# A change to a kernel

A Trainium2 kernel in Tile for eight cores. Each change is traced through the code before it is run; then its result is given, and at the end why.

## The kernel

This version passes the check below.

~~~python
from concourse import mybir
from concourse.masks import make_identity
FP = mybir.dt.float32
BF = mybir.dt.bfloat16
ACTF = mybir.ActivationFunctionType
ALU = mybir.AluOpType
AX = mybir.AxisListType
H = 16
NQ = 28
W = H * NQ
NT = 12
TL = 93
SHIFT = 40.0
SCALE = 128.0 ** -0.5
EPS = 1e-5
def input_shard_spec():
    c = ("core_a", "core_b", "hbm")
    return {"x": (c, None, None), "ctx_2048": (c, None, None)}
class K:
    def __init__(self, tc, ins, outs):
        self.tc, self.nc, self.ins, self.out = tc, tc.nc, ins, outs[0]
    def w(self, name):
        return self.ins["L0_xattn_" + name]
    def load(self):
        nc, cp, ins = self.nc, self.const, self.ins
        self.x_in = cp.tile([56, 256], BF, name="x_in")
        nc.sync.dma_start(out=self.x_in[:], in_=ins["x"][0])
        ctx = ins["ctx_2048"][0]
        self.ctx = cp.tile([128, NT, 256], BF, name="ctx")
        nc.vector.memset(self.ctx[0:1, NT - 1, :], 0.0)
        nc.scalar.dma_start(out=self.ctx[:, 0:11, :], in_=ctx[0:1408, :].rearrange("(p i) d -> p i d", i=11))
        nc.scalar.dma_start(out=self.ctx[1:81, 11, :], in_=ctx[1408:1488, :])
        nc.scalar.dma_start(out=self.ctx[81:93, 11, :], in_=ctx[1488:1500, :])
        self.vec = {}
        rows = {
            "a": [("ln1_scale", 2), ("ln1_offset", 2), ("bq1", 16)],
            "b": [("bk1", 16), ("bias_k1", 16), ("bv1", 16), ("bo1", 2)],
            "c": [("ln2_scale", 2), ("ln2_offset", 2), ("bq2", 16), ("bk2", 16), ("bias_k2", 16), ("bv2", 16), ("bo2", 2)],
            "d": [("ln_mlp_scale", 2), ("ln_mlp_offset", 2), ("b_fc1", 8), ("b_fc2", 2)],
        }
        self.rowt = {}
        def vecs(grp):
            n = sum(r for _, r in rows[grp])
            t = cp.tile([n, 128], BF, name="vr_" + grp)
            o = 0
            for nm, r in rows[grp]:
                src = self.w(nm)
                if nm.startswith("bias"):
                    s = src[0, 0]
                else:
                    s = src.rearrange("(r p) -> r p", p=128)
                nc.gpsimd.dma_start(out=t[o:o + r, :], in_=s)
                o += r
            self.rowt[grp] = (t, n)
        def brow(L):
            bv = cp.tile([1, 2048], BF, name=f"bvr{L}")
            bb = cp.tile([1, 2048], BF, name=f"bbr{L}")
            nc.gpsimd.dma_start(out=bv[:], in_=self.w(f"bv{L}")[None, :])
            nc.gpsimd.dma_start(out=bb[:], in_=self.w(f"bias_v{L}")[0].rearrange("a h k -> a (h k)"))
            return bv, bb
        self.rows = rows
        vecs("a")
        vecs("b")
        self.br = {1: brow(1)}
        self.wt = {}
        def wqk(nm, half):
            t = cp.tile([128, 2, 1024], BF, name=f"{nm}_{half}")
            nc.sync.dma_start(out=t[:], in_=self.w(nm).rearrange("(a p) n -> p a n", p=128)[:, :, half * 1024:(half + 1) * 1024])
            self.wt[nm, half] = t
        def wo(nm):
            t = cp.tile([128, H, 256], BF, name=nm)
            nc.sync.dma_start(out=t[:], in_=self.w(nm).rearrange("(h p) n -> p h n", p=128))
            self.wt[nm] = t
        wqk("wk1", 0)
        wqk("wq1", 0)
        wqk("wk1", 1)
        wqk("wq1", 1)
        for half in range(2):
            wqk("wk2", half)
        for half in range(2):
            wqk("wv1", half)
        wo("wo1")
        for half in range(2):
            wqk("wq2", half)
        for half in range(2):
            wqk("wv2", half)
        wo("wo2")
        vecs("c")
        self.br[2] = brow(2)
        vecs("d")
        t = cp.tile([128, 2, 1024], BF, name="w_fc1")
        nc.sync.dma_start(out=t[:], in_=self.w("w_fc1").rearrange("(a p) n -> p a n", p=128))
        self.wt["w_fc1"] = t
        t = cp.tile([128, 8, 256], BF, name="w_fc2")
        nc.sync.dma_start(out=t[:], in_=self.w("w_fc2").rearrange("(h p) n -> p h n", p=128))
        self.wt["w_fc2"] = t
    def consts(self):
        nc, cp = self.nc, self.const
        self.idb = cp.tile([128, 128], BF, name="idb")
        make_identity(nc, self.idb[:])
        self.idf = cp.tile([128, 128], FP, name="idf")
        nc.vector.tensor_copy(self.idf[:], self.idb[:])
        self.ones = cp.tile([128, 128], BF, name="ones")
        nc.vector.memset(self.ones[:], 1.0)
        self.avg = cp.tile([128, 128], FP, name="avg")
        nc.vector.memset(self.avg[:], 1.0 / 256.0)
        self.e0 = cp.tile([128, TL], BF, name="e0")
        nc.vector.memset(self.e0[:], 0.0)
        nc.vector.memset(self.e0[:, 0:1], 1.0)
        self.shift = cp.tile([128, 1], FP, name="shift")
        nc.vector.memset(self.shift[:], -SHIFT)
        self.eps = cp.tile([128, 1], FP, name="eps")
        nc.vector.memset(self.eps[:], EPS)
        self.bvd = {}
        for L in (1, 2):
            t = cp.tile([TL, 2048], BF, name=f"bvd{L}")
            nc.gpsimd.memset(t[:], 0.0)
            self.bvd[L] = t
    def vec_cols(self, grp):
        nc = self.nc
        t, n = self.rowt[grp]
        ps = self.pp.tile([128, 128], BF, name="pj", tag="pj")
        nc.tensor.transpose(ps[:, 0:n], t[:], self.idb[0:n, 0:n])
        c = self.const.tile([128, n], FP, name="vc_" + grp)
        nc.vector.tensor_copy(c[:], ps[:, 0:n])
        o = 0
        for nm, r in self.rows[grp]:
            self.vec[nm] = c[:, o:o + r]
            o += r
    def kb(self, L):
        nc = self.nc
        t = self.const.tile([128, H], FP, name=f"kb{L}")
        nc.vector.tensor_sub(t[:], self.vec[f"bias_k{L}"], self.vec[f"bk{L}"])
        self.vec[f"kb{L}"] = t
        t = self.const.tile([128, H], BF, name=f"bvb{L}")
        nc.vector.tensor_copy(t[:], self.vec[f"bv{L}"])
        self.vec[f"bvb{L}"] = t
        bv, bb = self.br[L]
        nc.gpsimd.tensor_sub(self.bvd[L][0:1, :], bb[:], bv[:])
    def copy(self, eng, o, i):
        if eng == "a":
            self.nc.scalar.copy(o, i)
        else:
            self.nc.vector.tensor_copy(o, i)
    def ctx_transposes(self):
        nc = self.nc
        self.ctxT = [self.const.tile([128, NT, 128], BF, name=f"ctxT{d}") for d in range(2)]
        k = 0
        for i0 in range(0, NT, 4):
            for d in range(2):
                ps = self.pp.tile([128, 4, 128], BF, name="pj", tag="pj")
                for j in range(4):
                    i = i0 + j
                    n = TL if i == NT - 1 else 128
                    nc.tensor.transpose(ps[:, j, 0:n], self.ctx[0:n, i, d * 128:(d + 1) * 128], self.idb[0:n, 0:n])
                e = "av"[k % 2]
                k += 1
                if i0 == 8:
                    self.copy(e, self.ctxT[d][:, 8:11, :], ps[:, 0:3, :])
                    self.copy(e, self.ctxT[d][:, 11, 0:TL], ps[:, 3, 0:TL])
                else:
                    self.copy(e, self.ctxT[d][:, i0:i0 + 4, :], ps[:])
    def wk_alloc(self, L):
        self.wkT = getattr(self, "wkT", {})
        for half in range(2):
            self.wkT[L, half] = self.const.tile([128, 8, 256], BF, name=f"wkT{L}_{half}")
    def wk_group(self, L, hp, eng):
        nc = self.nc
        half, h0 = hp // 4, (hp % 4) * 2
        wk = self.wt[f"wk{L}", half]
        ps = self.pp.tile([128, 2, 2, 128], BF, name="pj", tag="pj")
        for j in range(2):
            for d in range(2):
                nc.tensor.transpose(ps[:, j, d, :], wk[:, d, (h0 + j) * 128:(h0 + j + 1) * 128], self.idb[:])
        self.copy(eng, self.wkT[L, half][:, h0:h0 + 2, :], ps[:].rearrange("p a b c -> p a (b c)"))
    def wout(self, nm, h):
        return self.wt[nm][:, h, :]
    def wcol(self, nm, d, h):
        return self.wt[nm, h // 8][:, d, (h % 8) * 128:(h % 8 + 1) * 128]
    def bo_eff(self, L):
        nc = self.nc
        ps = self.pp.tile([128, 2], FP, name="pj", tag="pj")
        for h in range(H):
            for d in range(2):
                nc.tensor.matmul(ps[:, d:d + 1], lhsT=self.wt[f"wo{L}"][:, h, d * 128:(d + 1) * 128],
                                 rhs=self.vec[f"bvb{L}"][:, h:h + 1], start=(h == 0 and d == 0), stop=(h == H - 1),
                                 skip_group_check=True)
        t = self.const.tile([128, 2], FP, name=f"boe{L}")
        nc.vector.tensor_add(t[:], ps[:], self.vec[f"bo{L}"])
        self.vec[f"boe{L}"] = t
    def new_x(self, g):
        return self.wk.tile([128, 2, 2, NQ], FP, name=f"xs{g}", tag=f"xs{g}", bufs=2)
    def ln(self, g, xs, sc, of, hT):
        nc, wk = self.nc, self.wk
        nc.vector.tensor_mul(xs[:, :, 1, :], xs[:, :, 0, :], xs[:, :, 0, :])
        ps = self.pp.tile([128, 2, NQ], FP, name="pj", tag="pj")
        for d in range(2):
            nc.tensor.matmul(ps[:], lhsT=self.avg[:], rhs=xs[:, d, :, :], start=(d == 0), stop=(d == 1))
        st = wk.tile([128, 2, NQ], FP, name=f"st{g}", tag=f"st{g}")
        nc.vector.tensor_copy(st[:], ps[:])
        m2 = wk.tile([128, NQ], FP, name=f"m2{g}", tag=f"m2{g}")
        nc.vector.tensor_mul(m2[:], st[:, 0, :], st[:, 0, :])
        nc.vector.tensor_sub(m2[:], st[:, 1, :], m2[:])
        rs = wk.tile([128, NQ], FP, name=f"rs{g}", tag=f"rs{g}")
        nc.scalar.activation(rs[:], m2[:], ACTF.Ln, bias=self.eps[:], scale=1.0)
        nc.scalar.activation(rs[:], rs[:], ACTF.Exp, scale=-0.5)
        xc = wk.tile([128, 2, NQ], FP, name=f"xc{g}", tag=f"xc{g}")
        nc.vector.tensor_sub(xc[:], xs[:, :, 0, :], st[:, 0:1, :].to_broadcast([128, 2, NQ]))
        nc.vector.tensor_mul(xc[:], xc[:], rs[:].unsqueeze(1).to_broadcast([128, 2, NQ]))
        for d in range(2):
            nc.vector.tensor_scalar(hT[:, d, :], xc[:, d, :], self.vec[sc][:, d:d + 1], self.vec[of][:, d:d + 1],
                                    op0=ALU.mult, op1=ALU.add)
    def proj_q(self, g, L, hT, qh, qt, hp0, hp1):
        nc = self.nc
        n = hp1 - hp0
        ps = self.pp.tile([128, n, NQ], FP, name="pj", tag="pj")
        for h in range(hp0, hp1):
            for d in range(2):
                nc.tensor.matmul(ps[:, h - hp0, :], lhsT=self.wcol(f"wq{L}", d, h), rhs=hT[:, d, :],
                                 start=(d == 0), stop=(d == 1))
        nc.vector.tensor_tensor(qh[:, hp0:hp1, :], ps[:], self.vec[f"bq{L}"][:, hp0:hp1].unsqueeze(2).to_broadcast([128, n, NQ]), op=ALU.add)
        pts = [self.pp.tile([128, n, NQ], FP, name="pj", tag="pj") for _ in range(2)]
        for d in range(2):
            for h in range(hp0, hp1):
                nc.tensor.matmul(pts[d][:, h - hp0, :], lhsT=self.wkT[L, h // 8][:, h % 8, d * 128:(d + 1) * 128],
                                 rhs=qh[:, h, :], start=True, stop=True)
        self.copy("a", qt[0][:, hp0:hp1, :], pts[0][:])
        self.copy("v", qt[1][:, hp0:hp1, :], pts[1][:])
    def bias_prod(self, g, L, qh):
        t = self.wk.tile([128, H, NQ], BF, name=f"bp{g}", tag=f"bp{g}")
        self.nc.gpsimd.tensor_mul(t[:], qh[:], self.vec[f"kb{L}"][:].unsqueeze(2).to_broadcast([128, H, NQ]))
        return t
    def attend(self, g, L, qt, bp, u, hooks=None):
        nc, wk = self.nc, self.wk
        qf = [q[:].rearrange("p h q -> p (h q)") for q in qt]
        acc = None
        prev = None
        for i in range(NT):
            n = TL if i == NT - 1 else 128
            s = self.ps.tile([128, W], FP, name="s", tag="s")
            nc.tensor.matmul(s[0:n, :], lhsT=self.ctxT[0][:, i, 0:n], rhs=qf[0], start=True, stop=False)
            nc.tensor.matmul(s[0:n, :], lhsT=self.ctxT[1][:, i, 0:n], rhs=qf[1], start=False, stop=(i < NT - 1))
            if i == NT - 1:
                nc.tensor.matmul(s[0:n, :], lhsT=self.e0[:], rhs=bp[:].rearrange("p h q -> p (h q)"), start=False, stop=True)
            p = wk.tile([128, W], BF, name="p", tag="p", bufs=5) if i < NT - 1 else wk.tile([128, W], BF, name="plast", tag=f"pl{g}")
            nc.scalar.activation(p[0:n, :], s[0:n, :], ACTF.Exp, bias=self.shift[0:n, :], scale=SCALE)
            for d in range(2):
                nc.tensor.matmul(u[:, d, 0:W], lhsT=self.ctx[0:n, i, d * 128:(d + 1) * 128], rhs=p[0:n, :],
                                 start=(i == 0), stop=(i == NT - 1))
            if i == 1:
                acc = wk.tile([128, W], FP, name=f"acc{g}", tag=f"acc{g}")
                nc.vector.tensor_add(acc[:], prev[:], p[:])
            elif 1 < i < NT - 2:
                nc.vector.tensor_add(acc[:], acc[:], p[:])
            elif i == NT - 2:
                accb = wk.tile([128, W], BF, name=f"accb{g}", tag=f"accb{g}")
                nc.vector.tensor_add(accb[:], acc[:], p[:])
            prev = p
            if hooks and i in hooks:
                hooks[i]()
        return accb, prev
    def finish(self, g, L, accb, pl, u, xs):
        nc, wk = self.nc, self.wk
        us = [wk.tile([128, H, NQ], BF, name=f"us{d}", tag=f"us{d}{g}") for d in range(2)]
        self.copy("a", us[0][:].rearrange("p h q -> p (h q)"), u[:, 0, 0:W])
        self.copy("v", us[1][:].rearrange("p h q -> p (h q)"), u[:, 1, 0:W])
        lp = self.pp.tile([112, 4], FP, name="pj", tag="pj")
        for j in range(4):
            nc.tensor.matmul(lp[:, j:j + 1], lhsT=accb[:, j * 112:(j + 1) * 112], rhs=self.ones[:, 0:1], start=True, stop=False)
            nc.tensor.matmul(lp[:, j:j + 1], lhsT=pl[0:TL, j * 112:(j + 1) * 112], rhs=self.ones[0:TL, 0:1], start=False, stop=True)
        rl = wk.tile([112, 4], FP, name=f"rl{g}", tag=f"rl{g}")
        nc.vector.reciprocal(rl[:], lp[:])
        dg = wk.tile([112, 4, 112], BF, name=f"dg{g}", tag=f"dg{g}")
        nc.vector.tensor_mul(dg[:], self.idb[0:112, 0:112].unsqueeze(1).to_broadcast([112, 4, 112]),
                             rl[:].unsqueeze(2).to_broadcast([112, 4, 112]))
        rb = self.pp.tile([128, W], FP, name="pj", tag="pj")
        nc.tensor.matmul(rb[:], lhsT=self.ones[0:112, :], rhs=dg[:].rearrange("p a b -> p (a b)"), start=True, stop=True)
        rbs = wk.tile([128, H, NQ], FP, name=f"rbs{g}", tag=f"rbs{g}")
        nc.scalar.copy(rbs[:].rearrange("p h q -> p (h q)"), rb[:])
        cs = wk.tile([128, H, NQ], BF, name=f"cs{g}", tag=f"cs{g}")
        xo = self.pp.tile([128, 2, NQ], FP, name="pj", tag="pj")
        for half in range(2):
            cp = self.pp.tile([128, 8, NQ], FP, name="pj", tag="pj")
            for h in range(half * 8, half * 8 + 8):
                nc.tensor.matmul(cp[:, h % 8, :], lhsT=self.bvd[L][:, h * 128:(h + 1) * 128], rhs=pl[0:TL, h * NQ:(h + 1) * NQ], start=True, stop=False)
                for d in range(2):
                    nc.tensor.matmul(cp[:, h % 8, :], lhsT=self.wcol(f"wv{L}", d, h), rhs=us[d][:, h, :], start=False, stop=(d == 1))
            sl = slice(half * 8, half * 8 + 8)
            nc.vector.tensor_mul(cs[:, sl, :], cp[:], rbs[:, sl, :])
        for h in range(H):
            for d in range(2):
                nc.tensor.matmul(xo[:, d, :], lhsT=self.wt[f"wo{L}"][:, h, d * 128:(d + 1) * 128], rhs=cs[:, h, :],
                                 start=(h == 0 and d == 0), stop=(h == H - 1), skip_group_check=True)
        xn = self.new_x(g)
        xb = wk.tile([128, 2, NQ], FP, name=f"xb{g}", tag=f"xb{g}")
        nc.vector.tensor_add(xb[:], xs[:, :, 0, :], self.vec[f"boe{L}"][:].unsqueeze(2).to_broadcast([128, 2, NQ]))
        nc.vector.tensor_add(xn[:, :, 0, :], xo[:], xb[:])
        return xn
    def body(self):
        tc, nc = self.tc, self.nc
        nc.scalar.preload_act_table_set("natural_log_exp_and_others")
        self.load()
        self.consts()
        xps = self.pp.tile([128, 2, 56], BF, name="pj", tag="pj")
        for d in range(2):
            nc.tensor.transpose(xps[:, d, :], self.x_in[:, d * 128:(d + 1) * 128], self.idb[0:56, 0:56])
        xs = []
        for g in range(2):
            t = self.new_x(g)
            nc.vector.tensor_copy(t[:, :, 0, :], xps[:, :, g * NQ:(g + 1) * NQ])
            xs.append(t)
        self.vec_cols("a")
        hT = [[self.wk.tile([128, 2, NQ], BF, name=f"hT{g}", tag=f"hT{g}") for g in range(2)]]
        for g in range(2):
            self.ln(g, xs[g], "ln1_scale", "ln1_offset", hT[0][g])
        self.wk_alloc(1)
        self.wk_alloc(2)
        def new_q(g):
            qh = self.wk.tile([128, H, NQ], BF, name=f"qh{g}", tag=f"qh{g}")
            qt = [self.wk.tile([128, H, NQ], BF, name=f"qt{g}{d}", tag=f"qt{g}{d}", bufs=2) for d in range(2)]
            return qh, qt
        q = {}
        for g in range(2):
            q[1, g] = new_q(g)
        for hp in range(4):
            self.wk_group(1, hp, "av"[hp % 2])
        for g in range(2):
            self.proj_q(g, 1, hT[0][g], *q[1, g], 0, 8)
        self.ctx_transposes()
        for hp in range(4, 8):
            self.wk_group(1, hp, "av"[hp % 2])
        for g in range(2):
            self.proj_q(g, 1, hT[0][g], *q[1, g], 8, 16)
        self.vec_cols("b")
        self.kb(1)
        bp = {}
        for g in range(2):
            bp[g] = self.bias_prod(g, 1, q[1, g][0])
        def u_tile():
            return self.pu.tile([128, 2, 512], FP, name="u", tag="u")
        def wk2(hp):
            return lambda: self.wk_group(2, hp, "a")
        hooks = {i: wk2(i - 2) for i in range(2, 10)}
        u = u_tile()
        acc, pl = self.attend(0, 1, q[1, 0][1], bp[0], u, hooks)
        self.bo_eff(1)
        self.vec_cols("c")
        self.kb(2)
        def post1(g, acc, pl, u):
            xs[g] = self.finish(g, 1, acc, pl, u, xs[g])
            hT2 = self.wk.tile([128, 2, NQ], BF, name=f"hT{g}", tag=f"hT{g}")
            self.ln(g, xs[g], "ln2_scale", "ln2_offset", hT2)
            q[2, g] = new_q(g)
            self.proj_q(g, 2, hT2, *q[2, g], 0, 8)
            self.proj_q(g, 2, hT2, *q[2, g], 8, 16)
            bp[g] = self.bias_prod(g, 2, q[2, g][0])
        post1(0, acc, pl, u)
        u = u_tile()
        acc, pl = self.attend(1, 1, q[1, 1][1], bp[1], u)
        post1(1, acc, pl, u)
        self.bo_eff(2)
        self.vec_cols("d")
        u = u_tile()
        acc, pl = self.attend(0, 2, q[2, 0][1], bp[0], u)
        h3 = self.wk.tile([128, 2, 56], BF, name="h3")
        xs[0] = self.finish(0, 2, acc, pl, u, xs[0])
        self.ln(0, xs[0], "ln_mlp_scale", "ln_mlp_offset", h3[:, :, 0:NQ])
        u = u_tile()
        acc, pl = self.attend(1, 2, q[2, 1][1], bp[1], u)
        xs[1] = self.finish(1, 2, acc, pl, u, xs[1])
        x3 = self.wk.tile([128, 2, 56], FP, name="x3")
        self.ln(1, xs[1], "ln_mlp_scale", "ln_mlp_offset", h3[:, :, NQ:56])
        for g in range(2):
            nc.gpsimd.tensor_add(x3[:, :, g * NQ:(g + 1) * NQ], xs[g][:, :, 0, :],
                                 self.vec["b_fc2"].unsqueeze(2).to_broadcast([128, 2, NQ]))
        gs = self.wk.tile([128, 8, 56], BF, name="gs")
        gb = self.wk.tile([128, 8, 56], FP, name="gb")
        for half in range(2):
            fp = self.pp.tile([128, 4, 56], FP, name="pj", tag="pj")
            for f in range(half * 4, half * 4 + 4):
                for d in range(2):
                    nc.tensor.matmul(fp[:, f % 4, :], lhsT=self.wt["w_fc1"][:, d, f * 128:(f + 1) * 128], rhs=h3[:, d, :],
                                     start=(d == 0), stop=(d == 1))
            sl = slice(half * 4, half * 4 + 4)
            nc.vector.tensor_tensor(gb[:, sl, :], fp[:], self.vec["b_fc1"][:, sl].unsqueeze(2).to_broadcast([128, 4, 56]), op=ALU.add)
            nc.scalar.activation(gs[:, sl, :], gb[:, sl, :], ACTF.Gelu)
        y = self.pp.tile([56, 256], FP, name="pj", tag="pj")
        for d in range(2):
            nc.tensor.matmul(y[:, d * 128:(d + 1) * 128], lhsT=x3[:, d, :], rhs=self.idf[:], start=(d == 0), stop=False, skip_group_check=True)
        for f in range(8):
            nc.tensor.matmul(y[:], lhsT=gs[:, f, :], rhs=self.wt["w_fc2"][:, f, :], start=False, stop=(f == 7), skip_group_check=True)
        ys = self.wk.tile([56, 256], BF, name="ys")
        nc.vector.tensor_copy(ys[:], y[:])
        every = self.const.tile([56, 8, 256], BF, name="every")
        with tc.collective(replica_groups=[list(range(8))], shared_outs=[every[:]], sems=1) as cc:
            (recv,) = cc.sems
            inc = cc.remote_dma_broadcast_einops(every[:], ys[:], remote_sem=recv, repeat="R p f -> S p R f")
            cc.wait_inc(recv, inc, acquire=[every[:]])
        nc.sync.dma_start(out=self.out.rearrange("b q d -> q b d"), in_=every[:])
def kernel(tc, ins, outs):
    k = K(tc, ins, outs)
    with tc.sbuf_pool(name="const", bufs=1) as k.const, tc.sbuf_pool(name="wk", bufs=1) as k.wk, \
            tc.psum_pool(name="ps", bufs=3) as k.ps, tc.psum_pool(name="pu", bufs=1) as k.pu, \
            tc.psum_pool(name="pp", bufs=3) as k.pp:
        k.body()
~~~

## The check

Each version is built for the chip and then run in the instruction-level simulator with its race detector on. The run must end, and the outputs must be finite and agree with the reference within bounds. A version can fail by a data race, a semaphore race, a deadlock, NaN or inf, wrong values, a read of memory that it has not written, or a refusal by the build. The simulator fills memory that was never written with NaN and refuses most reads of bytes that still belong to an earlier tile. Tile gives a tile its slot at its first write; tiles of one tag take their slots in the order in which the code first writes them, while other ready work may be reordered; a deadlock over slots is found when the kernel is built. The race detector takes semaphore waits and drains, with what follows from them, as order. Queue order serves between TensorE's matmuls and transposes, except in the row-tile case below; on another engine it does not order a compute instruction's write after an earlier compute instruction's read, whatever the distance. It also counts as data races, when nothing orders them, two engines on one PSUM bank and 32-partition quadrant, reads included; two matmuls from different row tiles of one tiling mode into one bank and quadrant; and two Pool instructions in which different Q7 cores both read or both write the same 16 partitions, the cores being counted from each operand's start partition. A wait on an engine's compute instruction covers its earlier compute instructions. Most reads of SBUF or PSUM bytes last written under another tensor's name are refused, padding included.

## Change 1, to the kernel above

~~~diff
--- before.py
+++ after.py
@@ -23,77 +23,74 @@
         return self.ins["L0_xattn_" + name]
     def load(self):
         nc, cp, ins = self.nc, self.const, self.ins
-        self.x_in = cp.tile([56, 256], BF, name="x_in")
-        nc.sync.dma_start(out=self.x_in[:], in_=ins["x"][0])
-        ctx = ins["ctx_2048"][0]
-        self.ctx = cp.tile([128, NT, 256], BF, name="ctx")
-        nc.vector.memset(self.ctx[0:1, NT - 1, :], 0.0)
-        nc.scalar.dma_start(out=self.ctx[:, 0:11, :], in_=ctx[0:1408, :].rearrange("(p i) d -> p i d", i=11))
-        nc.scalar.dma_start(out=self.ctx[1:81, 11, :], in_=ctx[1408:1488, :])
-        nc.scalar.dma_start(out=self.ctx[81:93, 11, :], in_=ctx[1488:1500, :])
-        self.vec = {}
-        rows = {
+        self.vec, self.rowt, self.wt, self.br = {}, {}, {}, {}
+        self.rows = {
             "a": [("ln1_scale", 2), ("ln1_offset", 2), ("bq1", 16)],
             "b": [("bk1", 16), ("bias_k1", 16), ("bv1", 16), ("bo1", 2)],
             "c": [("ln2_scale", 2), ("ln2_offset", 2), ("bq2", 16), ("bk2", 16), ("bias_k2", 16), ("bv2", 16), ("bo2", 2)],
             "d": [("ln_mlp_scale", 2), ("ln_mlp_offset", 2), ("b_fc1", 8), ("b_fc2", 2)],
         }
-        self.rowt = {}
-        def vecs(grp):
-            n = sum(r for _, r in rows[grp])
+        def vecs(grp, eng):
+            n = sum(r for _, r in self.rows[grp])
             t = cp.tile([n, 128], BF, name="vr_" + grp)
             o = 0
-            for nm, r in rows[grp]:
+            for nm, r in self.rows[grp]:
                 src = self.w(nm)
-                if nm.startswith("bias"):
-                    s = src[0, 0]
-                else:
-                    s = src.rearrange("(r p) -> r p", p=128)
-                nc.gpsimd.dma_start(out=t[o:o + r, :], in_=s)
+                s = src[0, 0] if nm.startswith("bias") else src.rearrange("(r p) -> r p", p=128)
+                eng.dma_start(out=t[o:o + r, :], in_=s)
                 o += r
             self.rowt[grp] = (t, n)
-        def brow(L):
+        def brow(L, eng):
             bv = cp.tile([1, 2048], BF, name=f"bvr{L}")
             bb = cp.tile([1, 2048], BF, name=f"bbr{L}")
-            nc.gpsimd.dma_start(out=bv[:], in_=self.w(f"bv{L}")[None, :])
-            nc.gpsimd.dma_start(out=bb[:], in_=self.w(f"bias_v{L}")[0].rearrange("a h k -> a (h k)"))
-            return bv, bb
-        self.rows = rows
-        vecs("a")
-        vecs("b")
-        self.br = {1: brow(1)}
-        self.wt = {}
-        def wqk(nm, half):
+            eng.dma_start(out=bv[:], in_=self.w(f"bv{L}")[None, :])
+            eng.dma_start(out=bb[:], in_=self.w(f"bias_v{L}")[0].rearrange("a h k -> a (h k)"))
+            self.br[L] = (bv, bb)
+        def wqk(nm, half, eng=nc.sync):
             t = cp.tile([128, 2, 1024], BF, name=f"{nm}_{half}")
-            nc.sync.dma_start(out=t[:], in_=self.w(nm).rearrange("(a p) n -> p a n", p=128)[:, :, half * 1024:(half + 1) * 1024])
+            eng.dma_start(out=t[:], in_=self.w(nm).rearrange("(a p) n -> p a n", p=128)[:, :, half * 1024:(half + 1) * 1024])
             self.wt[nm, half] = t
-        def wo(nm):
-            t = cp.tile([128, H, 256], BF, name=nm)
+        def wo(nm, key, h):
+            t = cp.tile([128, h, 256], BF, name=nm)
             nc.sync.dma_start(out=t[:], in_=self.w(nm).rearrange("(h p) n -> p h n", p=128))
-            self.wt[nm] = t
+            self.wt[key] = t
+        ctx = ins["ctx_2048"][0]
+        self.ctx = [cp.tile([128, 4, 256], BF, name=f"ctx{i}") for i in range(3)]
+        nc.vector.memset(self.ctx[2][0:1, 3, :], 0.0)
+        main = ctx[0:1408, :].rearrange("(p i) d -> p i d", i=11)
+        self.x_in = cp.tile([56, 256], BF, name="x_in")
+        nc.sync.dma_start(out=self.x_in[:], in_=ins["x"][0])
+        vecs("a", nc.scalar)
         wqk("wk1", 0)
         wqk("wq1", 0)
+        nc.sync.dma_start(out=self.ctx[0][:], in_=main[:, 0:4, :])
+        nc.sync.dma_start(out=self.ctx[1][:], in_=main[:, 4:8, :])
+        nc.sync.dma_start(out=self.ctx[2][:, 0:3, :], in_=main[:, 8:11, :])
+        nc.sync.dma_start(out=self.ctx[2][1:81, 3, :], in_=ctx[1408:1488, :])
+        nc.sync.dma_start(out=self.ctx[2][81:93, 3, :], in_=ctx[1488:1500, :])
+        vecs("b", nc.gpsimd)
+        brow(1, nc.gpsimd)
         wqk("wk1", 1)
         wqk("wq1", 1)
         for half in range(2):
             wqk("wk2", half)
         for half in range(2):
             wqk("wv1", half)
-        wo("wo1")
+        wo("wo1", "wo1", H)
         for half in range(2):
             wqk("wq2", half)
+        vecs("c", nc.gpsimd)
+        brow(2, nc.gpsimd)
         for half in range(2):
             wqk("wv2", half)
-        wo("wo2")
-        vecs("c")
-        self.br[2] = brow(2)
-        vecs("d")
+        wo("wo2", "wo2", H)
+        vecs("d", nc.gpsimd)
         t = cp.tile([128, 2, 1024], BF, name="w_fc1")
         nc.sync.dma_start(out=t[:], in_=self.w("w_fc1").rearrange("(a p) n -> p a n", p=128))
         self.wt["w_fc1"] = t
-        t = cp.tile([128, 8, 256], BF, name="w_fc2")
-        nc.sync.dma_start(out=t[:], in_=self.w("w_fc2").rearrange("(h p) n -> p h n", p=128))
-        self.wt["w_fc2"] = t
+        wo("w_fc2", "w_fc2", 8)
+    def ctx_t(self, n, i, d):
+        return self.ctx[i // 4][0:n, i % 4, d * 128:(d + 1) * 128]
     def consts(self):
         nc, cp = self.nc, self.const
         self.idb = cp.tile([128, 128], BF, name="idb")
@@ -111,6 +108,8 @@
         nc.vector.memset(self.shift[:], -SHIFT)
         self.eps = cp.tile([128, 1], FP, name="eps")
         nc.vector.memset(self.eps[:], EPS)
+    def consts2(self):
+        nc, cp = self.nc, self.const
         self.bvd = {}
         for L in (1, 2):
             t = cp.tile([TL, 2048], BF, name=f"bvd{L}")
@@ -142,24 +141,22 @@
             self.nc.scalar.copy(o, i)
         else:
             self.nc.vector.tensor_copy(o, i)
-    def ctx_transposes(self):
-        nc = self.nc
-        self.ctxT = [self.const.tile([128, NT, 128], BF, name=f"ctxT{d}") for d in range(2)]
-        k = 0
-        for i0 in range(0, NT, 4):
-            for d in range(2):
-                ps = self.pp.tile([128, 4, 128], BF, name="pj", tag="pj")
-                for j in range(4):
-                    i = i0 + j
-                    n = TL if i == NT - 1 else 128
-                    nc.tensor.transpose(ps[:, j, 0:n], self.ctx[0:n, i, d * 128:(d + 1) * 128], self.idb[0:n, 0:n])
-                e = "av"[k % 2]
-                k += 1
-                if i0 == 8:
-                    self.copy(e, self.ctxT[d][:, 8:11, :], ps[:, 0:3, :])
-                    self.copy(e, self.ctxT[d][:, 11, 0:TL], ps[:, 3, 0:TL])
-                else:
-                    self.copy(e, self.ctxT[d][:, i0:i0 + 4, :], ps[:])
+    def ctx_transposes(self, gi):
+        nc = self.nc
+        if gi == 0:
+            self.ctxT = {(d, k): self.const.tile([128, 4, 128], BF, name=f"ctxT{d}_{k}") for d in range(2) for k in range(3)}
+        for d in range(2):
+            ps = self.pp.tile([128, 4, 128], BF, name="pj", tag="pj")
+            for j in range(4):
+                n = TL if gi * 4 + j == NT - 1 else 128
+                nc.tensor.transpose(ps[:, j, 0:n], self.ctx_t(n, gi * 4 + j, d), self.idb[0:n, 0:n])
+            e = "av"[d]
+            t = self.ctxT[d, gi]
+            if gi == 2:
+                self.copy(e, t[:, 0:3, :], ps[:, 0:3, :])
+                self.copy(e, t[:, 3, 0:TL], ps[:, 3, 0:TL])
+            else:
+                self.copy(e, t[:], ps[:])
     def wk_alloc(self, L):
         self.wkT = getattr(self, "wkT", {})
         for half in range(2):
@@ -226,81 +223,101 @@
                                  rhs=qh[:, h, :], start=True, stop=True)
         self.copy("a", qt[0][:, hp0:hp1, :], pts[0][:])
         self.copy("v", qt[1][:, hp0:hp1, :], pts[1][:])
-    def bias_prod(self, g, L, qh):
-        t = self.wk.tile([128, H, NQ], BF, name=f"bp{g}", tag=f"bp{g}")
-        self.nc.gpsimd.tensor_mul(t[:], qh[:], self.vec[f"kb{L}"][:].unsqueeze(2).to_broadcast([128, H, NQ]))
-        return t
-    def attend(self, g, L, qt, bp, u, hooks=None):
+    def new_bp(self, g):
+        return self.wk.tile([128, H, NQ], BF, name=f"bp{g}", tag=f"bp{g}", bufs=2)
+    def bias_prod(self, L, qh, t, h0, h1):
+        self.nc.gpsimd.tensor_mul(t[:, h0:h1, :], qh[:, h0:h1, :], self.vec[f"kb{L}"][:, h0:h1].unsqueeze(2).to_broadcast([128, h1 - h0, NQ]))
+    def attend(self, g, L, h0, h1, qt, bp, hooks=None):
         nc, wk = self.nc, self.wk
-        qf = [q[:].rearrange("p h q -> p (h q)") for q in qt]
-        acc = None
+        nh = h1 - h0
+        w = nh * NQ
+        whole = w > 256
+        qf = [q[:, h0:h1, :].rearrange("p h q -> p (h q)") for q in qt]
+        if whole:
+            ut = [self.pu.tile([128, 512], FP, name="u", tag="u") for _ in range(2)]
+            u = [t[:, 0:w] for t in ut]
+        else:
+            ut = self.pu.tile([128, 2, 256], FP, name="u", tag="u")
+            u = [ut[:, d, 0:w] for d in range(2)]
+        acc = wk.tile([128, w], FP, name=f"acc{g}", tag=f"acc{g}")
+        accb = wk.tile([128, w], BF, name=f"accb{g}", tag=f"accb{g}")
         prev = None
         for i in range(NT):
             n = TL if i == NT - 1 else 128
-            s = self.ps.tile([128, W], FP, name="s", tag="s")
-            nc.tensor.matmul(s[0:n, :], lhsT=self.ctxT[0][:, i, 0:n], rhs=qf[0], start=True, stop=False)
-            nc.tensor.matmul(s[0:n, :], lhsT=self.ctxT[1][:, i, 0:n], rhs=qf[1], start=False, stop=(i < NT - 1))
+            st = self.ps.tile([128, 512], FP, name="s", tag="s")
+            s = st[0:n, 0:w]
+            for d in range(2):
+                nc.tensor.matmul(s, lhsT=self.ctxT[d, i // 4][:, i % 4, 0:n], rhs=qf[d], start=(d == 0), stop=(d == 1 and i < NT - 1))
             if i == NT - 1:
-                nc.tensor.matmul(s[0:n, :], lhsT=self.e0[:], rhs=bp[:].rearrange("p h q -> p (h q)"), start=False, stop=True)
-            p = wk.tile([128, W], BF, name="p", tag="p", bufs=5) if i < NT - 1 else wk.tile([128, W], BF, name="plast", tag=f"pl{g}")
-            nc.scalar.activation(p[0:n, :], s[0:n, :], ACTF.Exp, bias=self.shift[0:n, :], scale=SCALE)
-            for d in range(2):
-                nc.tensor.matmul(u[:, d, 0:W], lhsT=self.ctx[0:n, i, d * 128:(d + 1) * 128], rhs=p[0:n, :],
-                                 start=(i == 0), stop=(i == NT - 1))
+                nc.tensor.matmul(s, lhsT=self.e0[:], rhs=bp[:, h0:h1, :].rearrange("p h q -> p (h q)"), start=False, stop=True)
+                p = wk.tile([128, w], BF, name="plast", tag="plast", bufs=2)
+            else:
+                p = wk.tile([128, w], BF, name="p", tag="p", bufs=5)
+            nc.scalar.activation(p[0:n, :], s, ACTF.Exp, bias=self.shift[0:n, :], scale=SCALE)
+            for d in range(2):
+                nc.tensor.matmul(u[d], lhsT=self.ctx_t(n, i, d), rhs=p[0:n, :],
+                                 start=(i == 0 and (whole or d == 0)), stop=(i == NT - 1), skip_group_check=not whole)
             if i == 1:
-                acc = wk.tile([128, W], FP, name=f"acc{g}", tag=f"acc{g}")
                 nc.vector.tensor_add(acc[:], prev[:], p[:])
             elif 1 < i < NT - 2:
                 nc.vector.tensor_add(acc[:], acc[:], p[:])
             elif i == NT - 2:
-                accb = wk.tile([128, W], BF, name=f"accb{g}", tag=f"accb{g}")
                 nc.vector.tensor_add(accb[:], acc[:], p[:])
             prev = p
             if hooks and i in hooks:
                 hooks[i]()
-        return accb, prev
-    def finish(self, g, L, accb, pl, u, xs):
+        return accb, prev, u
+    def values(self, g, L, h0, h1, att, cs):
         nc, wk = self.nc, self.wk
-        us = [wk.tile([128, H, NQ], BF, name=f"us{d}", tag=f"us{d}{g}") for d in range(2)]
-        self.copy("a", us[0][:].rearrange("p h q -> p (h q)"), u[:, 0, 0:W])
-        self.copy("v", us[1][:].rearrange("p h q -> p (h q)"), u[:, 1, 0:W])
-        lp = self.pp.tile([112, 4], FP, name="pj", tag="pj")
-        for j in range(4):
+        accb, pl, u = att
+        nh = h1 - h0
+        w = nh * NQ
+        nj = w // 112
+        us = [wk.tile([128, nh, NQ], BF, name=f"us{d}", tag=f"us{d}{g}") for d in range(2)]
+        self.copy("a", us[0][:].rearrange("p h q -> p (h q)"), u[0])
+        self.copy("v", us[1][:].rearrange("p h q -> p (h q)"), u[1])
+        lp = self.pp.tile([112, nj], FP, name="pj", tag="pj")
+        for j in range(nj):
             nc.tensor.matmul(lp[:, j:j + 1], lhsT=accb[:, j * 112:(j + 1) * 112], rhs=self.ones[:, 0:1], start=True, stop=False)
             nc.tensor.matmul(lp[:, j:j + 1], lhsT=pl[0:TL, j * 112:(j + 1) * 112], rhs=self.ones[0:TL, 0:1], start=False, stop=True)
-        rl = wk.tile([112, 4], FP, name=f"rl{g}", tag=f"rl{g}")
+        rl = wk.tile([112, nj], FP, name=f"rl{g}", tag=f"rl{g}")
         nc.vector.reciprocal(rl[:], lp[:])
-        dg = wk.tile([112, 4, 112], BF, name=f"dg{g}", tag=f"dg{g}")
-        nc.vector.tensor_mul(dg[:], self.idb[0:112, 0:112].unsqueeze(1).to_broadcast([112, 4, 112]),
-                             rl[:].unsqueeze(2).to_broadcast([112, 4, 112]))
-        rb = self.pp.tile([128, W], FP, name="pj", tag="pj")
+        dg = wk.tile([112, nj, 112], BF, name=f"dg{g}", tag=f"dg{g}")
+        nc.vector.tensor_mul(dg[:], self.idb[0:112, 0:112].unsqueeze(1).to_broadcast([112, nj, 112]),
+                             rl[:].unsqueeze(2).to_broadcast([112, nj, 112]))
+        rb = self.pp.tile([128, w], FP, name="pj", tag="pj")
         nc.tensor.matmul(rb[:], lhsT=self.ones[0:112, :], rhs=dg[:].rearrange("p a b -> p (a b)"), start=True, stop=True)
-        rbs = wk.tile([128, H, NQ], FP, name=f"rbs{g}", tag=f"rbs{g}")
+        rbs = wk.tile([128, nh, NQ], FP, name=f"rbs{g}", tag=f"rbs{g}")
         nc.scalar.copy(rbs[:].rearrange("p h q -> p (h q)"), rb[:])
-        cs = wk.tile([128, H, NQ], BF, name=f"cs{g}", tag=f"cs{g}")
+        for c0 in range(0, nh, 8):
+            cp = self.pp.tile([128, 8, NQ], FP, name="pj", tag="pj")
+            for j in range(8):
+                k = c0 + j
+                h = h0 + k
+                nc.tensor.matmul(cp[:, j, :], lhsT=self.bvd[L][:, h * 128:(h + 1) * 128], rhs=pl[0:TL, k * NQ:(k + 1) * NQ], start=True, stop=False)
+                for d in range(2):
+                    nc.tensor.matmul(cp[:, j, :], lhsT=self.wcol(f"wv{L}", d, h), rhs=us[d][:, k, :], start=False, stop=(d == 1))
+            nc.vector.tensor_mul(cs[:, h0 + c0:h0 + c0 + 8, :], cp[:], rbs[:, c0:c0 + 8, :])
+    def new_cs(self, g):
+        return self.wk.tile([128, H, NQ], BF, name=f"cs{g}", tag=f"cs{g}")
+    def residual(self, g, L, cs, xs):
+        nc, wk = self.nc, self.wk
+        xb = wk.tile([128, 2, NQ], FP, name=f"xb{g}", tag=f"xb{g}")
+        nc.gpsimd.tensor_add(xb[:], xs[:, :, 0, :], self.vec[f"boe{L}"][:].unsqueeze(2).to_broadcast([128, 2, NQ]))
         xo = self.pp.tile([128, 2, NQ], FP, name="pj", tag="pj")
-        for half in range(2):
-            cp = self.pp.tile([128, 8, NQ], FP, name="pj", tag="pj")
-            for h in range(half * 8, half * 8 + 8):
-                nc.tensor.matmul(cp[:, h % 8, :], lhsT=self.bvd[L][:, h * 128:(h + 1) * 128], rhs=pl[0:TL, h * NQ:(h + 1) * NQ], start=True, stop=False)
-                for d in range(2):
-                    nc.tensor.matmul(cp[:, h % 8, :], lhsT=self.wcol(f"wv{L}", d, h), rhs=us[d][:, h, :], start=False, stop=(d == 1))
-            sl = slice(half * 8, half * 8 + 8)
-            nc.vector.tensor_mul(cs[:, sl, :], cp[:], rbs[:, sl, :])
         for h in range(H):
             for d in range(2):
                 nc.tensor.matmul(xo[:, d, :], lhsT=self.wt[f"wo{L}"][:, h, d * 128:(d + 1) * 128], rhs=cs[:, h, :],
                                  start=(h == 0 and d == 0), stop=(h == H - 1), skip_group_check=True)
         xn = self.new_x(g)
-        xb = wk.tile([128, 2, NQ], FP, name=f"xb{g}", tag=f"xb{g}")
-        nc.vector.tensor_add(xb[:], xs[:, :, 0, :], self.vec[f"boe{L}"][:].unsqueeze(2).to_broadcast([128, 2, NQ]))
         nc.vector.tensor_add(xn[:, :, 0, :], xo[:], xb[:])
         return xn
     def body(self):
         tc, nc = self.tc, self.nc
+        self.consts()
+        self.load()
         nc.scalar.preload_act_table_set("natural_log_exp_and_others")
-        self.load()
-        self.consts()
+        self.consts2()
         xps = self.pp.tile([128, 2, 56], BF, name="pj", tag="pj")
         for d in range(2):
             nc.tensor.transpose(xps[:, d, :], self.x_in[:, d * 128:(d + 1) * 128], self.idb[0:56, 0:56])
@@ -310,64 +327,72 @@
             nc.vector.tensor_copy(t[:, :, 0, :], xps[:, :, g * NQ:(g + 1) * NQ])
             xs.append(t)
         self.vec_cols("a")
-        hT = [[self.wk.tile([128, 2, NQ], BF, name=f"hT{g}", tag=f"hT{g}") for g in range(2)]]
+        hT = [self.wk.tile([128, 2, NQ], BF, name=f"hT{g}", tag=f"hT{g}") for g in range(2)]
         for g in range(2):
-            self.ln(g, xs[g], "ln1_scale", "ln1_offset", hT[0][g])
+            self.ln(g, xs[g], "ln1_scale", "ln1_offset", hT[g])
         self.wk_alloc(1)
         self.wk_alloc(2)
         def new_q(g):
-            qh = self.wk.tile([128, H, NQ], BF, name=f"qh{g}", tag=f"qh{g}")
+            qh = self.wk.tile([128, H, NQ], BF, name=f"qh{g}", tag=f"qh{g}", bufs=2)
             qt = [self.wk.tile([128, H, NQ], BF, name=f"qt{g}{d}", tag=f"qt{g}{d}", bufs=2) for d in range(2)]
             return qh, qt
-        q = {}
-        for g in range(2):
-            q[1, g] = new_q(g)
+        q = {(1, g): new_q(g) for g in range(2)}
         for hp in range(4):
             self.wk_group(1, hp, "av"[hp % 2])
-        for g in range(2):
-            self.proj_q(g, 1, hT[0][g], *q[1, g], 0, 8)
-        self.ctx_transposes()
-        for hp in range(4, 8):
-            self.wk_group(1, hp, "av"[hp % 2])
-        for g in range(2):
-            self.proj_q(g, 1, hT[0][g], *q[1, g], 8, 16)
+        self.proj_q(0, 1, hT[0], *q[1, 0], 0, 8)
+        for gi in range(3):
+            self.ctx_transposes(gi)
         self.vec_cols("b")
         self.kb(1)
-        bp = {}
-        for g in range(2):
-            bp[g] = self.bias_prod(g, 1, q[1, g][0])
-        def u_tile():
-            return self.pu.tile([128, 2, 512], FP, name="u", tag="u")
-        def wk2(hp):
-            return lambda: self.wk_group(2, hp, "a")
-        hooks = {i: wk2(i - 2) for i in range(2, 10)}
-        u = u_tile()
-        acc, pl = self.attend(0, 1, q[1, 0][1], bp[0], u, hooks)
+        bp = {0: self.new_bp(0), 1: self.new_bp(1)}
+        self.bias_prod(1, q[1, 0][0], bp[0], 0, 8)
+        def late(k):
+            def f():
+                if k < 4:
+                    self.wk_group(1, 4 + k, "av"[k % 2])
+                elif k == 4:
+                    self.proj_q(0, 1, hT[0], *q[1, 0], 8, 16)
+                    self.bias_prod(1, q[1, 0][0], bp[0], 8, 16)
+                elif k == 5:
+                    self.proj_q(1, 1, hT[1], *q[1, 1], 0, 8)
+                    self.proj_q(1, 1, hT[1], *q[1, 1], 8, 16)
+                    self.bias_prod(1, q[1, 1][0], bp[1], 0, 16)
+            return f
+        att = self.attend(0, 1, 0, 8, q[1, 0][1], bp[0], {2 + k: late(k) for k in range(6)})
+        cs = self.new_cs(0)
+        hooks = {i: (lambda hp: lambda: self.wk_group(2, hp, "a"))(i - 2) for i in range(2, 10)}
+        att2 = self.attend(0, 1, 8, 16, q[1, 0][1], bp[0], hooks)
+        self.values(0, 1, 0, 8, att, cs)
         self.bo_eff(1)
         self.vec_cols("c")
         self.kb(2)
-        def post1(g, acc, pl, u):
-            xs[g] = self.finish(g, 1, acc, pl, u, xs[g])
+        def post1(g, cs):
+            xs[g] = self.residual(g, 1, cs, xs[g])
             hT2 = self.wk.tile([128, 2, NQ], BF, name=f"hT{g}", tag=f"hT{g}")
             self.ln(g, xs[g], "ln2_scale", "ln2_offset", hT2)
             q[2, g] = new_q(g)
             self.proj_q(g, 2, hT2, *q[2, g], 0, 8)
             self.proj_q(g, 2, hT2, *q[2, g], 8, 16)
-            bp[g] = self.bias_prod(g, 2, q[2, g][0])
-        post1(0, acc, pl, u)
-        u = u_tile()
-        acc, pl = self.attend(1, 1, q[1, 1][1], bp[1], u)
-        post1(1, acc, pl, u)
+            bp[g] = self.new_bp(g)
+            self.bias_prod(2, q[2, g][0], bp[g], 0, 16)
+        self.values(0, 1, 8, 16, att2, cs)
+        post1(0, cs)
+        att = self.attend(1, 1, 0, 16, q[1, 1][1], bp[1])
+        cs = self.new_cs(1)
+        self.values(1, 1, 0, 16, att, cs)
+        post1(1, cs)
         self.bo_eff(2)
         self.vec_cols("d")
-        u = u_tile()
-        acc, pl = self.attend(0, 2, q[2, 0][1], bp[0], u)
+        att = self.attend(0, 2, 0, 16, q[2, 0][1], bp[0])
         h3 = self.wk.tile([128, 2, 56], BF, name="h3")
-        xs[0] = self.finish(0, 2, acc, pl, u, xs[0])
+        cs = self.new_cs(0)
+        self.values(0, 2, 0, 16, att, cs)
+        xs[0] = self.residual(0, 2, cs, xs[0])
         self.ln(0, xs[0], "ln_mlp_scale", "ln_mlp_offset", h3[:, :, 0:NQ])
-        u = u_tile()
-        acc, pl = self.attend(1, 2, q[2, 1][1], bp[1], u)
-        xs[1] = self.finish(1, 2, acc, pl, u, xs[1])
+        att = self.attend(1, 2, 0, 16, q[2, 1][1], bp[1])
+        cs = self.new_cs(1)
+        self.values(1, 2, 0, 16, att, cs)
+        xs[1] = self.residual(1, 2, cs, xs[1])
         x3 = self.wk.tile([128, 2, 56], FP, name="x3")
         self.ln(1, xs[1], "ln_mlp_scale", "ln_mlp_offset", h3[:, :, NQ:56])
         for g in range(2):
@@ -400,6 +425,6 @@
 def kernel(tc, ins, outs):
     k = K(tc, ins, outs)
     with tc.sbuf_pool(name="const", bufs=1) as k.const, tc.sbuf_pool(name="wk", bufs=1) as k.wk, \
-            tc.psum_pool(name="ps", bufs=3) as k.ps, tc.psum_pool(name="pu", bufs=1) as k.pu, \
+            tc.psum_pool(name="ps", bufs=3) as k.ps, tc.psum_pool(name="pu", bufs=2) as k.pu, \
             tc.psum_pool(name="pp", bufs=3) as k.pp:
         k.body()
~~~

### Trace

1. Hunks in order.
- `load`: `self.ctx` becomes three tiles `[128, 4, 256]`. Vector group "a" moves to `nc.scalar`, ctx loads move to `nc.sync`, and `wo` takes a key and a head count.
- `consts` is split, with `bvd` in `consts2`. `ctx_transposes(gi)` fills six `ctxT[d, k]` tiles.
- `bias_prod` works on a head range, with tag `bp{g}` at bufs=2.
- `attend` works on heads h0:h1; `u` is one shared bank or two banks; `plast` becomes one tag with bufs=2.
- `finish` splits into `values` and `residual`; `xb` moves to gpsimd.
- `body`: consts come before load, layer 1 of group 0 runs as two half attends, and projections move into hooks. Tag `qh{g}` gets bufs=2 and `pu` gets bufs=2.

2. Loads. Is every ctx byte that is read also written? `main[:, 0:4]`, `main[:, 4:8]` and `main[:, 8:11]` fill i=0..10. Row 0 of `ctx[2][:, 3]` comes from the memset, rows 1:81 and 81:93 from two DMAs. `ctx_t(93, 11, d)` reads `ctx[2][0:93, 3, ...]`, exactly those rows. `ctx_t(128, 5, d)` reads `ctx[1][:, 1]`. Covered.

3. Group "a" on `nc.scalar`. The Trainium skill's DMA page ties a casting DMA to GpSimd. Would `ln1_scale` need a cast into the BF tile? The input dtypes are not printed. `x` and all weights reach BF tiles through `nc.sync` in the passing code, so those are bf16; whether the vectors are bf16 too is left out. No name in group "a" starts with "bias", so the address form is the plain rearrange.

4. `ctx_transposes`. For gi=2, j=3, n=93: the transpose writes `ps[:, 3, 0:93]`. Since 93 is odd, the half-word after it is zeroed, and element 93 is never read. The copies take `0:3` and `[3, 0:TL]`. `attend` at i=11 reads `ctxT[d, 2][:, 3, 0:93]`. Each d has its own `ps` and one engine, so there is no cross-engine bank use after the PE wait.

5. PSUM space: `ps` 3 × 2 KiB, `pu` 2 × 2 KiB (`[128, 512]` and `[128, 2, 256]` FP are both 2048 bytes), `pp` 3. That is exactly eight banks. In SBUF, the const tiles come to roughly 136 KiB and the work tiles to under 40 KiB, well below 208 KiB.

6. Half attend, w = 8 × 28 = 224, so `whole` is false. `u[0]` and `u[1]` share a bank. With i=0, d=0, `start` is true and clears the bank's bits. With d=1, `start` is false, the bits there are clear, and the matmul overwrites. For i=1 both add; i=11 ends. Both i=0 matmuls need the same `p` and `ctx[0]` and are written in order d=0, d=1. This is the skill's idiom of `first_mm` only on the first matmul in a bank, with disjoint columns. Values are right.

7. Same bank, evacuation: `self.copy("a", ..., u[0])` on ScalarE and `self.copy("v", ..., u[1])` on VectorE now read one bank, where the old tile gave each d its own 2 KiB. The skill counts read against read as a collision. Both APs belong to one tile `ut`, and Tile serializes any same-bank pair of two engines within a tensor. The second copy therefore waits for the first.

8. Whole attend, w=448: two `u` tiles, one bank each, `start=(i == 0)` for each d. They need both `pu` slots. Before `attend(1, 1, 0, 16)` the two half tiles are released by the copies in `values(0, 1, 0, 8)` and `values(0, 1, 8, 16)`, both earlier in code and independent of the new attend.

9. Tag `accb0` has one slot. The second half attend writes its `accb` at i=10, while the first `accb` is still to be read by `lp` in `values(0, 1, 0, 8, ...)`, later in code. Is there a cycle? The blocked instruction is the second `accb` add. For the first `lp` matmuls: `accb` and `plast` of half 1 are complete, and the `pj` slot comes after the eight `wk_group(2, hp)` tiles from i=2..9. Those depend only on `wk2` and ACT copies. None of this needs the second `accb`. Ready work may pass the blocked add, so `lp` runs, its slot frees and the add follows. `p` (five slots) holds i=10 meanwhile, and i=11 uses `plast`, whose second slot is free. The next `p` users are in `attend(1, ...)`, which has four other slots. No cycle.

10. `acc0`: the second is written at i=1, after the first's last read at i=10 of the earlier attend. `us00`, `rl0`, `dg0`, `rbs0` of the second `values` wait on matmuls of the first, all earlier in code. `pj` order is lp, rb, cp, bo_eff, vec "c", lp, ..., and each tile depends only on earlier ones.

11. Hooks. k=0..3 at i=2..5 write `wkT[1, 1]`. k=4 at i=6 projects heads 8..16 of group 0 into `qt[..][:, 8:16]` and `bp[0][:, 8:16]`; k=5 at i=7 does group 1 in full. The first attend reads only `0:8` of `qt` and `bp`, written before it by `proj_q(0, ..., 0, 8)` and `bias_prod(..., 0, 8)`. `kb1` and `bq1` exist, since `vec_cols("a")`, `vec_cols("b")` and `kb(1)` run earlier. The old `hT` tiles are last read at k=4 and k=5, before `post1` writes their successors.

12. `values` indices: nh=8, nj=2. `lp` column j covers 112 = 4 × 28 columns. Each column's pair of matmuls finishes before the next `start`. For h0=8, j=7: k=7, h=15, `pl[0:93, 196:224]`, `us[d][:, 7, :]`, `bvd` columns 1920:2048, write to `cs[:, 8:16, :]`. For the whole case c0=8, k=15, slice 420:448. Two halves fill `cs` before `residual` reads all 16 heads.

13. `residual` on Pool: inputs `xs` and `boe{L}`, output `xb`, all SBUF and all from partition 0. `boe1` comes from `bo_eff(1)` ahead of `post1(0)`, and `boe2` ahead of the layer 2 residuals. `xo` is read only by VectorE. Every Pool operand starts at partition 0, so the Q7 cores' shares line up.

14. `consts2` memsets `bvd` before `kb` writes row 0, and `self.idb` exists before the first transpose. `wo("w_fc2", "w_fc2", 8)` gives the same tile as before.

15. Weighing: no certain fault was found. The riskiest new access is the pair of copies on one `u` bank, closed by `ut` being a single tile whose cross-engine accesses Tile orders. Next is the single `accb0` slot, closed by the first `lp` depending on nothing behind the blocked add. The unprinted dtype of group "a" remains a small risk of a build refusal. The forecast is that it passes.

Verdict before the run: it passes the check (chance of passing: 80 in 100).

### Result

The version passed the check.

## Why change 1 passed

A near version deadlocked:

~~~text
concourse.bass_interp.DeadlockException: Deadlock detected!
Tile u_1032 (needed by I-1041, InstMatmult from kernel.py::258) is waiting for a slot of tag 'u' (without tag= or offset=, a tile's tag is its name) of pool 'pu' (bufs=1); all of that tag's slots are held by u_1031.
Tile p_1077 (needed by I-1078, InstActivation from kernel.py::256) is waiting for a slot of tag 'p' (without tag= or offset=, a tile's tag is its name) of pool 'wk' (bufs=5); all of that tag's slots are held by p_1038, p_1045, p_1053, p_1061, p_1069.
[cut]
~~~

From that version to this one:

~~~diff
--- before.py
+++ after.py
@@ -426,5 +426,5 @@
     k = K(tc, ins, outs)
     with tc.sbuf_pool(name="const", bufs=1) as k.const, tc.sbuf_pool(name="wk", bufs=1) as k.wk, \
-            tc.psum_pool(name="ps", bufs=3) as k.ps, tc.psum_pool(name="pu", bufs=1) as k.pu, \
+            tc.psum_pool(name="ps", bufs=3) as k.ps, tc.psum_pool(name="pu", bufs=2) as k.pu, \
             tc.psum_pool(name="pp", bufs=3) as k.pp:
         k.body()
~~~

The easiest place to break is the whole attend. There `ut = [self.pu.tile([128, 512], FP, name="u", tag="u") for _ in range(2)]` takes two tiles of one tag, and every trip accumulates into both. The first tile cannot be released before the evacuation that follows trip 11, and with five `p` slots, each held until its d=1 matmul, the trips cannot get that far before the second tile is written, so both must hold a slot together. `tc.psum_pool(name="pu", bufs=2)` provides that; with three `ps` and three `pp` banks it fills the eight banks exactly.

The near version differs only in `bufs=1`. Its message shows `u_1032` waiting while `u_1031` holds the only slot, the two tiles of one whole attend: only that branch takes two `u` tiles in a row, and their numbers are consecutive. The d=1 matmul I-1041 cannot be issued, so no `p` gets its last reader. The five `p` slots fill (trips 0 to 4) and `p_1077`, trip 5, waits. `u_1031` needs the later trips and the later trips need `p`, so the cycle never opens.

The deciding rule comes from the message and the code: tiles of one tag that are live together need that many slots. Before the change, one `[128, 2, 512]` tile held both halves, so `bufs=1` sufficed. Within the half attends both halves share one tile; Tile's same-bank ordering within a tensor covers their two evacuations.

On a chip. No chip run of this version is shown, and a pass in the simulator leaves that open.

The trace in hindsight. The forecast was right. Steps 5 and 8 together decide it: two `u` tiles per whole attend, two `pu` slots, eight banks. Step 15 ranked the shared-bank copies and `accb0` higher and left the slot count out of its risks.

Step 5 is false twice. "roughly 136 KiB" is about 132 KiB for the const tiles, and "under 40 KiB" is about 43.4 KiB for the work tiles. The total, about 175 KiB, still fits 208.

Step 10 is false in "wait on matmuls of the first" for `rl0` and `rbs0`: their last readers are `nc.vector.tensor_mul` into `dg` and into `cs`.

Step 3 rested on unprinted dtypes; the pass settles that the build accepts group "a" on `nc.scalar`. The pass also settles the `accb0` doubt of step 9.

To carry over. When one accumulator tile is split into several tiles of one tag that a loop fills together, count how many are live at once and check the pool's `bufs` and the eight PSUM banks against that count.
